# Reordered operand splits with per-part window semaphores, finer convolution waits, and rescheduled early residual loads

A Trainium2 kernel in raw Bass, reviewed for correctness before it was run.

## The reference

~~~python
import numpy as np
import jax
import jax.numpy as jnp
def _softmax(x, axis=-1):
    return jax.nn.softmax(x, axis=axis)
def _gelu(x):
    return jax.nn.gelu(x, approximate=True)
def _silu(x):
    return jax.nn.silu(x)
def _sigmoid(x):
    return jax.nn.sigmoid(x)
def _layernorm(x, axis=-1, eps=1e-05):
    m = jnp.mean(x, axis=axis, keepdims=True)
    v = jnp.var(x, axis=axis, keepdims=True)
    return (x - m) / jnp.sqrt(v + eps)
def _scatter_add(tgt, idx, src, axis=0):
    return tgt.at[idx].add(src)
def _segment_sum(src, seg, n):
    return jax.ops.segment_sum(src, seg, n)
kernel_name = 'mk_conv_seq_d1_conv_nchw256_r4_849ad8'
def setup_inputs(seed: int=0):
    np.random.seed(seed)
    _w = jnp.asarray
    def _rec_inputs():
        import jax
        import jax.numpy as jnp
        _gk = jax.random.key(seed)
        x = -0.0003957 + 1 * jax.random.normal(jax.random.fold_in(_gk, 1), (16, 64, 56, 56), jnp.float32)
        return x
    x = _rec_inputs()
    def _L0_conv_setup():
        import jax, jax.numpy as jnp
        import numpy as np
        EPS = 1e-05
        CG_GROUPS = 4
        CG_ALPHA = 2.0
        def conv3x3(x, w, stride=1):
            return jax.lax.conv_general_dilated(x, w, window_strides=(stride, stride), padding=((1, 1), (1, 1)), dimension_numbers=('NCHW', 'OIHW', 'NCHW'))
        def qconv_cg(x, w, theta):
            cin = x.shape[1]
            base = cin // CG_GROUPS
            yp = conv3x3(x[:, :base], w[:, :base])
            yr = conv3x3(x[:, base:], w[:, base:])
            d = jax.nn.sigmoid(CG_ALPHA * (yp - theta[None, :, None, None]))
            return yp + d * yr
        def bn(x, gamma, beta, mean, var):
            inv = gamma * jax.lax.rsqrt(var + EPS)
            return x * inv[None, :, None, None] + (beta - mean * inv)[None, :, None, None]
        key = jax.random.key(seed)
        k0, k1, k2 = jax.random.split(key, 3)
        C = 64
        x = jax.random.normal(k0, (16, C, 56, 56), jnp.float32)
        scale = 1.0 / np.sqrt(C * 9)
        w_a = jax.random.normal(k1, (C, C, 3, 3), jnp.float32) * scale
        w_b = jax.random.normal(k2, (C, C, 3, 3), jnp.float32) * scale
        z = jnp.zeros((C,), jnp.float32)
        o = jnp.ones((C,), jnp.float32)
        return dict(x=x, w_a=w_a, theta_a=z, gamma_a=o, beta_a=z, mean_a=z, var_a=o, w_b=w_b, theta_b=z, gamma_b=o, beta_b=z, mean_b=z, var_b=o)
    _L0_conv_all = _L0_conv_setup()
    _L0_conv_in = {k: v for k, v in _L0_conv_all.items() if k in ('w_a', 'theta_a', 'gamma_a', 'beta_a', 'mean_a', 'var_a', 'w_b', 'theta_b', 'gamma_b', 'beta_b', 'mean_b', 'var_b')}
    del _L0_conv_all
    return {'x': x, 'L0_conv_w_a': _L0_conv_in['w_a'], 'L0_conv_theta_a': _L0_conv_in['theta_a'], 'L0_conv_gamma_a': _L0_conv_in['gamma_a'], 'L0_conv_beta_a': _L0_conv_in['beta_a'], 'L0_conv_mean_a': _L0_conv_in['mean_a'], 'L0_conv_var_a': _L0_conv_in['var_a'], 'L0_conv_w_b': _L0_conv_in['w_b'], 'L0_conv_theta_b': _L0_conv_in['theta_b'], 'L0_conv_gamma_b': _L0_conv_in['gamma_b'], 'L0_conv_beta_b': _L0_conv_in['beta_b'], 'L0_conv_mean_b': _L0_conv_in['mean_b'], 'L0_conv_var_b': _L0_conv_in['var_b']}
def reference(x, L0_conv_w_a, L0_conv_theta_a, L0_conv_gamma_a, L0_conv_beta_a, L0_conv_mean_a, L0_conv_var_a, L0_conv_w_b, L0_conv_theta_b, L0_conv_gamma_b, L0_conv_beta_b, L0_conv_mean_b, L0_conv_var_b):
    import jax
    import jax.numpy as jnp
    def _L0_conv_ref(x, w_a, theta_a, gamma_a, beta_a, mean_a, var_a, w_b, theta_b, gamma_b, beta_b, mean_b, var_b):
        import jax, jax.numpy as jnp
        import numpy as np
        EPS = 1e-05
        CG_GROUPS = 4
        CG_ALPHA = 2.0
        def conv3x3(x, w, stride=1):
            return jax.lax.conv_general_dilated(x, w, window_strides=(stride, stride), padding=((1, 1), (1, 1)), dimension_numbers=('NCHW', 'OIHW', 'NCHW'))
        def qconv_cg(x, w, theta):
            cin = x.shape[1]
            base = cin // CG_GROUPS
            yp = conv3x3(x[:, :base], w[:, :base])
            yr = conv3x3(x[:, base:], w[:, base:])
            d = jax.nn.sigmoid(CG_ALPHA * (yp - theta[None, :, None, None]))
            return yp + d * yr
        def bn(x, gamma, beta, mean, var):
            inv = gamma * jax.lax.rsqrt(var + EPS)
            return x * inv[None, :, None, None] + (beta - mean * inv)[None, :, None, None]
        h = jax.nn.relu(bn(qconv_cg(x, w_a, theta_a), gamma_a, beta_a, mean_a, var_a))
        h = bn(qconv_cg(h, w_b, theta_b), gamma_b, beta_b, mean_b, var_b)
        return jax.nn.relu(x + h)
    def _gn(v, G=32, eps=1e-05):
        B_, C_, H_, W_ = v.shape
        g = v.reshape(B_, G, C_ // G, H_, W_)
        m = jnp.mean(g, axis=(2, 3, 4), keepdims=True)
        s = jnp.var(g, axis=(2, 3, 4), keepdims=True)
        return ((g - m) / jnp.sqrt(s + eps)).reshape(v.shape)
    def _ln_c(v, eps=1e-06):
        m = jnp.mean(v, axis=1, keepdims=True)
        s = jnp.var(v, axis=1, keepdims=True)
        return (v - m) / jnp.sqrt(s + eps)
    def _ln_t(v, eps=1e-05):
        m = jnp.mean(v, axis=-1, keepdims=True)
        s = jnp.var(v, axis=-1, keepdims=True)
        return (v - m) / jnp.sqrt(s + eps)
    def _to_tokens(v):
        B_, C_, H_, W_ = v.shape
        return v.reshape(B_, C_, H_ * W_).transpose(0, 2, 1)
    def _from_tokens(t, like):
        B_, C_, H_, W_ = like.shape
        return t.transpose(0, 2, 1).reshape(B_, C_, H_, W_)
    x = _L0_conv_ref(x, L0_conv_w_a, L0_conv_theta_a, L0_conv_gamma_a, L0_conv_beta_a, L0_conv_mean_a, L0_conv_var_a, L0_conv_w_b, L0_conv_theta_b, L0_conv_gamma_b, L0_conv_beta_b, L0_conv_mean_b, L0_conv_var_b)
    return x
_drawn_inputs = setup_inputs
def setup_inputs(seed=0):
    import zlib
    import numpy as np
    out = dict(_drawn_inputs(seed))
    spreads = {'L0_conv_theta_a': (0.0, 0.428),
     'L0_conv_gamma_a': (1.0, 0.2),
     'L0_conv_beta_a': (0.0, 0.1),
     'L0_conv_mean_a': (0.0, 0.1),
     'L0_conv_var_a': (1.0, 0.2),
     'L0_conv_theta_b': (0.0, 0.352),
     'L0_conv_gamma_b': (1.0, 0.2),
     'L0_conv_beta_b': (0.0, 0.1),
     'L0_conv_mean_b': (0.0, 0.1),
     'L0_conv_var_b': (1.0, 0.2)}
    factors = {}
    for name, (base, spread) in spreads.items():
        noise = np.random.default_rng([zlib.crc32(name.encode()), seed]).standard_normal(out[name].shape)
        drawn = base * np.exp(spread * noise) if base else spread * noise
        out[name] = jnp.asarray(drawn.astype(out[name].dtype))
    for name, factor in factors.items():
        out[name] = (out[name] * factor).astype(out[name].dtype)
    return out
~~~

## The kernel before

This version passed the check below.

~~~python
from contextlib import ExitStack
import concourse.bass as bass
from concourse import mybir
ALU = mybir.AluOpType
ACT = mybir.ActivationFunctionType
F32 = mybir.dt.float32
F32R = mybir.dt.float32r
P = 128
EPS = 1e-5
ALPHA = 2.0
GROUPS = 4
TAPS = 3
RING = 4
BANK = 512
def gated_conv_pair_kernel(nc, x, w_a, theta_a, gamma_a, beta_a, mean_a, var_a,
                           w_b, theta_b, gamma_b, beta_b, mean_b, var_b, out):
    B, C, H, W = x.shape
    assert 2 * C == P and H % 8 == 0
    BASE = C // GROUPS
    MID = 2 * BASE
    SLOTS = H // 2
    HALF = SLOTS // 2
    BLK = HALF // 2
    N = BLK * W
    PADW = W + 2
    assert N <= BANK and 4 * MID == P and 8 * BASE == P
    with ExitStack() as ctx:
        def sb(name, shape, dt=F32):
            return ctx.enter_context(nc.sbuf_tensor(name, shape, dt))
        def sem(name):
            return ctx.enter_context(nc.semaphore(name))
        x_pair = sb("x_pair", [P, RING * SLOTS * W])
        h_pair = sb("h_pair", [P, SLOTS, W])
        win_mid = [sb(f"win_mid{k}", [P, SLOTS, W]) for k in range(2)]
        win_be = [sb(f"win_be{k}", [P, SLOTS, W]) for k in range(2)]
        mid_hi = [sb(f"mid_hi{k}", [P, SLOTS, PADW], F32R) for k in range(2)]
        mid_lo = [sb(f"mid_lo{k}", [P, SLOTS, PADW], F32R) for k in range(2)]
        base_hl = [sb(f"base_hl{k}", [P, SLOTS, PADW], F32R) for k in range(2)]
        last_lh = [sb(f"last_lh{k}", [P, SLOTS, PADW], F32R) for k in range(2)]
        base_hh = [sb(f"base_hh{k}", [P, SLOTS, PADW], F32R) for k in range(2)]
        last_hh = [sb(f"last_hh{k}", [P, SLOTS, PADW], F32R) for k in range(2)]
        gate = sb("gate", [P, 2, 2, N])
        gated = sb("gated", [P, 2, 2, N])
        mixed = sb("mixed", [P, 2, 2, N])
        rows_out = sb("rows_out", [P, HALF, 2, W])
        w_nat = [sb(f"w_nat{k}", [C, C, TAPS, TAPS]) for k in range(2)]
        SECTIONS = ((BASE, MID), (0, BASE), (C - BASE, BASE))
        w_pad = [[sb(f"w_pad{k}_{t}", [C, TAPS, TAPS + 2, n]) for t, (c0, n) in enumerate(SECTIONS)]
                 for k in range(2)]
        w_hi = [[sb(f"w_hi{k}_{t}", [P, TAPS, P], F32R) for t in range(3)] for k in range(2)]
        w_lo = [[sb(f"w_lo{k}_{t}", [P, TAPS, P], F32R) for t in range(3)] for k in range(2)]
        w_two = [[sb(f"w_two{k}_{t}", [P, P], F32R) for t in range(1, 3)] for k in range(2)]
        ident = sb("ident", [C, C])
        prm_rows = sb("prm_rows", [10, P])
        prm = sb("prm", [P, 2, 5])
        veps = sb("veps", [P, 2])
        rvar = sb("rvar", [P, 2])
        rstd0 = sb("rstd0", [P, 2])
        sq = sb("sq", [P, 2])
        corr = sb("corr", [P, 2])
        rstd = sb("rstd", [P, 2])
        inv = sb("inv", [P, 2])
        mi = sb("mi", [P, 2])
        shift = sb("shift", [P, 2])
        gate_bias = sb("gate_bias", [P, 2])
        psum = ctx.enter_context(nc.psum_tensor("acc", [P, 8, BANK], F32))
        w_landed = [sem(f"w_landed{c}") for c in "ab"]
        prm_landed = sem("prm_landed")
        ident_ready = sem("ident_ready")
        wpad_ready = sem("wpad_ready")
        wt_ready = sem("wt_ready")
        whi_ready = sem("whi_ready")
        wlo_ready = sem("wlo_ready")
        prmdup_ready = sem("prmdup_ready")
        prmT_ready = sem("prmT_ready")
        rvar_ready = sem("rvar_ready")
        rstd0_ready = sem("rstd0_ready")
        prm_chain = sem("prm_chain")
        consts_ready = sem("consts_ready")
        rows_zero = sem("rows_zero")
        cols_zero = sem("cols_zero")
        x_landed = sem("x_landed")
        base_landed = sem("base_landed")
        mid_landed = [sem(f"mid_landed{t}") for t in range(2)]
        be_landed = [sem(f"be_landed{t}") for t in range(2)]
        hi_ready = [sem(f"hi_ready{c}") for c in "ab"]
        lo_ready = [sem(f"lo_ready{c}") for c in "ab"]
        hh_landed = [[sem(f"hh_landed{t}_{g}") for g in range(2)] for t in range(2)]
        spread_started = sem("spread_started")
        wtwo_ready = sem("wtwo_ready")
        yp_ready = [sem(f"yp_ready{c}") for c in "ab"]
        yr_ready = [sem(f"yr_ready{c}") for c in "ab"]
        gate_ready = [sem(f"gate_ready{c}") for c in "ab"]
        gated_ready = [sem(f"gated_ready{c}") for c in "ab"]
        mixed_ready = [sem(f"mixed_ready{c}") for c in "ab"]
        resid_ready = sem("resid_ready")
        h_ready = sem("h_ready")
        out_ready = sem("out_ready")
        out_stored = [sem(f"out_stored{g}") for g in range(2)]
        def halves(i, g):
            return 2 * i + g + 1
        SPLITS = 4
        def splits(i, g, n=SPLITS):
            return 2 * SPLITS * i + SPLITS * g + n
        MID_DMAS, BE_DMAS, HH_DMAS = 4, 8, 2
        def tile_set(k, i):
            turned = isinstance(i, int) and i == (0, B - 1)[k]
            return k if turned else 1 - k
        def landed(k, i, dmas):
            turned = isinstance(i, int) and i == (0, B - 1)[k]
            users = ((1, B)[k] if turned else (i, i + 2)[k])
            by_pool = 4 if dmas == BE_DMAS and k == 1 else 0
            return 16 * (dmas * users - by_pool)
        def user_before(k, i, inner):
            if not on(i, inner, 1, B - 1 + (k == 0)):
                return None if k == 0 else (0, i)
            return None if k == 0 and not on(i, inner, 2, B) else (k, i - 1)
        def x_at(i):
            start = (i % RING) * (SLOTS * W)
            return x_pair[:, bass.ds(start, SLOTS * W)]
        def weight_parts(t):
            U, L = slice(P // 2, P), slice(0, P // 2)
            return ((slice(0, P), slice(0, P)),) if t == 0 else ((L, L), (U, L))
        def half_slots(g):
            return slice(g * HALF, (g + 1) * HALF)
        def banks(g, kind):
            b = 4 * g + 2 * kind
            return psum[:, b:b + 2, 0:N]
        FIRST, LAST = 0, B + 1
        def steps(eng, body):
            body(0)
            body(1)
            with eng.Fori(2, B - 2) as i:
                body(i, True)
            for i in range(B - 2, B + 2):
                body(i)
        def on(i, inner, low, high):
            return inner or low <= i < high
        def load_windows(eng, k, i, take, row_dims=False, parts=range(3)):
            t = tile_set(k, i)
            for part in parts:
                dst, p0, n, c0, landed_in = (
                    (win_mid[t], 0, MID, BASE, mid_landed[t]),
                    (win_be[t], 0, BASE, 0, be_landed[t] if eng is not nc.gpsimd else base_landed),
                    (win_be[t], P // 2, BASE, C - BASE, be_landed[t]))[part]
                for r in range(4):
                    q = (r + 1) % 2
                    off = (r - 1 - q) // 2
                    lo, hi = max(0, -off), min(SLOTS, SLOTS - off)
                    to = dst[p0 + r * n:p0 + (r + 1) * n, lo:hi, :]
                    eng.dma_start(to if row_dims else to.rearrange("c s w -> c (s w)"),
                                  take(q, c0, n, lo + off, hi + off)).then_inc(landed_in, 16)
        def windows_from(pair):
            return lambda q, c0, n, s0, s1: pair[q * C + c0:q * C + c0 + n, s0 * W:s1 * W]
        def wait_windows_split(eng, k, i, inner):
            before = user_before(k, i, inner)
            if before:
                eng.wait_ge(hi_ready[before[0]], splits(before[1], 1))
                eng.wait_ge(lo_ready[before[0]], splits(before[1], 1))
        def pool_helps(i):
            return isinstance(i, int) and i in (0, B - 1)
        h_flat = h_pair[:].rearrange("p s w -> p (s w)")
        block = ctx.enter_context(nc.Block())
        @block.sync
        def _(sp):
            x_rows = x.rearrange("b c (s q) w -> b q c s w", q=2)
            out_rows = out.rearrange("b c (g s) w -> b g c (s w)", g=2)
            def load_x(i):
                for q in range(2):
                    dst = x_at(i)[q * C:(q + 1) * C, :].rearrange("c (s w) -> c s w", w=W)
                    src = x_rows[bass.ds(i, 1), q].rearrange("b c s w -> (b c) s w")
                    sp.dma_start(dst, src).then_inc(x_landed, 16)
            def store(i, g):
                sp.wait_ge(out_ready, 2 * halves(i, g))
                dst = out_rows[bass.ds(i, 1), g].rearrange("b c n -> (b c) n")
                sp.dma_start(dst, rows_out[g * C:(g + 1) * C].rearrange("c s q w -> c (s q w)")
                             ).then_inc(out_stored[g], 16)
            for k, w in enumerate((w_a, w_b)):
                sp.dma_start(w_nat[k][:].rearrange("o i a b -> o (i a b)"),
                             w.rearrange("o i a b -> o (i a b)")).then_inc(w_landed[k], 16)
            sp.wait_ge(rows_zero, 1)
            for i in range(2):
                load_windows(sp, 0, i,
                             lambda q, c0, n, s0, s1: x_rows[i, q, c0:c0 + n, s0:s1], True)
            load_x(2)
            def body(i, inner=False):
                if on(i, inner, 1, B - 1):
                    sp.wait_ge(x_landed, 32 * (i + 2) if inner or i > 1 else 32 * 2)
                    wait_windows_split(sp, 0, i + 1, inner)
                    load_windows(sp, 0, i + 1, windows_from(x_at(i + 1)))
                if not inner and i == 1:
                    load_x(1)
                if on(i, inner, 2, B + 2):
                    store(i - 2, 1)
                if on(i, inner, 1, B - 2):
                    if on(i, inner, 2, B):
                        sp.wait_ge(resid_ready, halves(i - 2, 1))
                    load_x(i + 2)
                if on(i, inner, 0, B):
                    sp.wait_ge(h_ready, halves(i, 1))
                    wait_windows_split(sp, 1, i, inner)
                    load_windows(sp, 1, i, windows_from(h_flat),
                                 parts=(0, 2) if pool_helps(i) else range(3))
                if not inner and i == 0:
                    load_x(0)
                if on(i, inner, 1, B + 1):
                    store(i - 1, 0)
            steps(sp, body)
            for g in range(2):
                sp.wait_ge(out_stored[g], 16 * B)
        @block.gpsimd
        def _(pool):
            nc.gpsimd.memset(ident[:], 0.0).then_inc(ident_ready, 1)
            pool.wait_ge(ident_ready, 1)
            nc.gpsimd.affine_select(out=ident[:], in_=ident[:], compare_op=ALU.not_equal, fill=1.0,
                                    base=0, pattern=[[-1, C]], channel_multiplier=1
                                    ).then_inc(ident_ready, 1)
            rows = [theta_a, gamma_a, beta_a, mean_a, var_a, theta_b, gamma_b, beta_b, mean_b, var_b]
            for n, v in enumerate(rows):
                pool.dma_start(prm_rows[n:n + 1, 0:C], v.rearrange("(a c) -> a c", a=1)
                               ).then_inc(prm_landed, 16)
            def spread(k, i):
                t = tile_set(k, i)
                flat_from = last_lh[t][P // 2:P].rearrange("p s w -> p (s w)").bitcast(F32)
                flat_to = last_hh[t][:].rearrange("p s w -> p (s w)").bitcast(F32)
                for g in range(2):
                    a, z = g * HALF * PADW, (g + 1) * HALF * PADW
                    pool.wait_ge(hi_ready[k], splits(i, g, 3))
                    pool.sem_inc(spread_started, 1)
                    for half in range(2):
                        pool.dma_start(flat_to[half * (P // 2):(half + 1) * (P // 2), a:z - 1],
                                       flat_from[:, a + half:z - 1 + half]
                                       ).then_inc(hh_landed[t][g], 16)
            pool.wait_ge(cols_zero, 1)
            spread(0, 0)
            def body(i, inner=False):
                if on(i, inner, 1, B + 1):
                    spread(1, i - 1)
                if on(i, inner, 0, B - 1):
                    spread(0, i + 1)
                if pool_helps(i):
                    pool.wait_ge(h_ready, halves(i, 1))
                    wait_windows_split(pool, 1, i, False)
                    load_windows(nc.gpsimd, 1, i, windows_from(h_flat), parts=(1,))
            steps(pool, body)
        @block.tensor
        def _(pe):
            pe.wait_ge(ident_ready, 2)
            for k in range(2):
                for t, (c0, n) in enumerate(SECTIONS):
                    pe.wait_ge(wpad_ready, 2 * (3 * k + t + 1))
                    for dx in range(TAPS):
                        for q in range(2):
                            last = pe.transpose(
                                psum[0:4 * n, 4 * k + t, (2 * dx + q) * C:(2 * dx + q + 1) * C],
                                w_pad[k][t][:, dx, 1 - q:5 - q, :].rearrange("o r c -> o (r c)"),
                                ident[:])
                    last.then_inc(wt_ready, 1)
            pe.wait_ge(wtwo_ready, 4)
            def conv(k, i, g):
                taps = range(TAPS)
                t = tile_set(k, i)
                mid_h, mid_l, base, last = mid_hi[t], mid_lo[t], base_hl[t], last_lh[t]
                yp = [(base, w_hi[k][1][:, dx], dx) for dx in taps]
                yp += [(base, w_lo[k][1][:, 2], 2), (base_hh[t], w_two[k][0][:], 0)]
                yr = [(mid_h, w_hi[k][0][:, dx], dx) for dx in taps]
                yr += [(mid_h, w_lo[k][0][:, dx], dx) for dx in taps]
                yr += [(mid_l, w_hi[k][0][:, dx], dx) for dx in taps]
                yr += [(last, w_hi[k][2][:, dx], dx) for dx in taps]
                yr += [(last, w_lo[k][2][:, 2], 2), (last_hh[t], w_two[k][1][:], 0)]
                pe.wait_ge(hi_ready[k], splits(i, g))
                pe.wait_ge(lo_ready[k], splits(i, g))
                for kind, units, done in ((0, yp, yp_ready[k]), (1, yr, yr_ready[k])):
                    for u, (m, w, dx) in enumerate(units):
                        if m is last_hh[t]:
                            pe.wait_ge(hh_landed[t][g], landed(k, i, HH_DMAS))
                        for b in range(2):
                            s0 = g * HALF + b * BLK
                            mm = pe.matmul(psum[:, 4 * g + 2 * kind + b, 0:N], w,
                                           m[:, s0:s0 + BLK, dx:dx + W],
                                           start=(u == 0), stop=(u == len(units) - 1))
                    mm.then_inc(done, 1)
                    if (isinstance(i, int) and (k, i, g, kind) == (0, 0, 0, 0)):
                        pe.wait_ge(prmdup_ready, 1)
                        pe.transpose(psum[:, 7, 0:10], prm_rows[:, :], ident[0:10, 0:10]
                                     ).then_inc(prmT_ready, 1)
            def body(i, inner=False):
                for g in range(2):
                    if on(i, inner, 0, B):
                        if on(i, inner, 2, B):
                            pe.wait_ge(mixed_ready[1], halves(i - 2, g))
                        elif i == 1:
                            pe.wait_ge(mixed_ready[0], halves(0, g))
                        conv(0, i, g)
                        if not inner and i == 0 and g == 0:
                            pe.wait_ge(wtwo_ready, 8)
                            pe.wait_ge(rvar_ready, 1)
                for g in range(2):
                    if on(i, inner, 1, B + 1):
                        if on(i, inner, 0, B):
                            pe.wait_ge(mixed_ready[0], halves(i, g))
                        else:
                            pe.wait_ge(mixed_ready[1], halves(i - 2, g))
                        conv(1, i - 1, g)
            steps(pe, body)
        @block.scalar
        def _(act):
            def weights_hi(k):
                for t in range(3):
                    act.wait_ge(wt_ready, 3 * k + t + 1)
                    for dst, src in weight_parts(t):
                        nc.scalar.activation(w_hi[k][t][dst].rearrange("p t m -> p (t m)"),
                                             psum[src, 4 * k + t, 0:TAPS * P], ACT.Copy
                                             ).then_inc(whi_ready, 1)
            def split_hi(k, i, g, inner, parts=range(SPLITS)):
                s = half_slots(g)
                U, L = slice(P // 2, P), slice(0, P // 2)
                t = tile_set(k, i)
                before = user_before(k, i, inner)
                if 0 in parts and before:
                    act.wait_ge(yr_ready[before[0]], halves(before[1], g))
                for n in parts:
                    if g == 0 and n == 0:
                        act.wait_ge(mid_landed[t], landed(k, i, MID_DMAS))
                    if g == 0 and n == 1:
                        act.wait_ge(be_landed[t], landed(k, i, BE_DMAS))
                        if k == 1 and pool_helps(i):
                            act.wait_ge(base_landed, 64 if i == 0 else 128)
                    dst, src = ((mid_hi[t][:], win_mid[t][:]), (base_hl[t][L], win_be[t][L]),
                                (last_lh[t][U], win_be[t][U]), (base_hh[t][L], win_be[t][L]))[n]
                    nc.scalar.activation(dst[:, s, 1:1 + W], src[:, s, :], ACT.Copy
                                         ).then_inc(hi_ready[k], 1)
            def open_gate(k, i, g):
                act.wait_ge(yp_ready[k], halves(i, g))
                nc.scalar.activation(gate[:, g], banks(g, 0), ACT.Sigmoid, scale=ALPHA,
                                     bias=gate_bias[:, k:k + 1]).then_inc(gate_ready[k], 1)
            def norm_h(i, g, inner):
                act.wait_ge(mixed_ready[0], halves(i, g))
                if on(i, inner, 1, B):
                    act.wait_ge(mid_landed[tile_set(1, i - 1)], landed(1, i - 1, MID_DMAS))
                    act.wait_ge(be_landed[tile_set(1, i - 1)], landed(1, i - 1, BE_DMAS))
                nc.scalar.activation(h_pair[:, half_slots(g), :].rearrange("p (b s) w -> p b (s w)", b=2),
                                     mixed[:, g], ACT.Relu, scale=inv[:, 0:1],
                                     bias=shift[:, 0:1]).then_inc(h_ready, 1)
            def finish(i, g, inner):
                act.wait_ge(resid_ready, halves(i, g))
                if on(i, inner, 1, B):
                    act.wait_ge(out_stored[g], 16 * i)
                for q in range(2):
                    nc.scalar.activation(
                        rows_out[g * C:(g + 1) * C, :, q, :],
                        gated[q * C:(q + 1) * C, g].rearrange("c b (s w) -> c (b s) w", w=W),
                        ACT.Relu, bias=shift[q * C:(q + 1) * C, 1:2]).then_inc(out_ready, 1)
            weights_hi(0)
            act.wait_ge(cols_zero, 1)
            split_hi(0, 0, 0, False)
            weights_hi(1)
            split_hi(0, 0, 1, False)
            act.wait_ge(rvar_ready, 2)
            nc.scalar.activation(rstd0[:], rvar[:], ACT.Sqrt).then_inc(rstd0_ready, 1)
            act.wait_ge(consts_ready, 1)
            def body(i, inner=False):
                a, b = on(i, inner, 0, B), on(i, inner, 1, B + 1)
                if not inner and i == 0:
                    for g in range(2):
                        open_gate(0, 0, g)
                        split_hi(0, 1, g, False)
                        norm_h(0, g, False)
                    return
                for g in range(2):
                    nxt = (1, i - 1, g) if b and (inner or i < B or g) else None
                    if nxt:
                        split_hi(*nxt, inner, range(3))
                    if a:
                        open_gate(0, i, g)
                    if g == 0 and on(i, inner, 2, B + 2):
                        finish(i - 2, 1, inner)
                    if g == 1 and a:
                        norm_h(i, 0, inner)
                    if nxt:
                        split_hi(*nxt, inner, [3])
                for g in range(2):
                    nxt = (0, i + 1, g) if on(i, inner, 1, B - 1) else None
                    if nxt:
                        split_hi(*nxt, inner, range(3))
                    if b:
                        open_gate(1, i - 1, g)
                    if g == 0 and a:
                        norm_h(i, 1, inner)
                    if g == 1 and b:
                        finish(i - 1, 0, inner)
                    if nxt:
                        split_hi(*nxt, inner, [3])
                if not inner and i == B - 1:
                    split_hi(1, i, 0, False)
            steps(act, body)
        @block.vector
        def _(dve):
            for k in range(2):
                for t in (win_mid[k], win_be[k]):
                    for s in (0, SLOTS - 1):
                        last = nc.vector.memset(t[:, s, :], 0.0)
            last.then_inc(rows_zero, 1)
            for k in range(2):
                for t in (mid_hi[k], mid_lo[k], base_hl[k], last_lh[k], base_hh[k]):
                    last = nc.vector.memset(t[:, :, 0:PADW:PADW - 1].bitcast(F32), 0.0)
            last.then_inc(cols_zero, 1)
            for k in range(2):
                dve.wait_ge(w_landed[k], 16)
                for t, (c0, n) in enumerate(SECTIONS):
                    nc.vector.memset(w_pad[k][t][:, :, 0:5:4, :], 0.0).then_inc(wpad_ready, 1)
                    nc.vector.tensor_copy(w_pad[k][t][:, :, 1:4, :],
                                          w_nat[k][:, c0:c0 + n].rearrange("o i a b -> o b a i")
                                          ).then_inc(wpad_ready, 1)
            def weights_lo(k):
                made = 0
                for t in range(3):
                    made += len(weight_parts(t))
                    dve.wait_ge(whi_ready, 5 * k + made)
                    for dst, src in weight_parts(t):
                        hi = w_hi[k][t][dst].rearrange("p t m -> p (t m)")
                        nc.vector.tensor_tensor(w_lo[k][t][dst].rearrange("p t m -> p (t m)"),
                                                psum[src, 4 * k + t, 0:TAPS * P], hi.bitcast(F32),
                                                ALU.subtract).then_inc(wlo_ready, 1)
                dve.wait_ge(wlo_ready, 5 * (k + 1))
                for t in range(1, 3):
                    for h in range(2):
                        part = slice(h * (P // 2), (h + 1) * (P // 2))
                        nc.vector.tensor_copy(w_two[k][t - 1][part], w_lo[k][t][part, h].bitcast(F32)
                                              ).then_inc(wtwo_ready, 1)
            chain = [0]
            def link(ins):
                chain[0] += 1
                ins.then_inc(prm_chain, 1)
                dve.wait_ge(prm_chain, chain[0])
            def batch_norms():
                dve.wait_ge(prmT_ready, 1)
                nc.vector.tensor_copy(prm[:].rearrange("p k n -> p (k n)"), psum[:, 7, 0:10]
                                      ).then_inc(rvar_ready, 1)
                dve.wait_ge(rvar_ready, 1)
                theta, gamma, beta, mean, var = (prm[:, :, n] for n in range(5))
                link(nc.vector.tensor_scalar(veps[:], var, EPS, None, ALU.add))
                nc.vector.reciprocal(rvar[:], veps[:]).then_inc(rvar_ready, 1)
                dve.wait_ge(rstd0_ready, 1)
                link(nc.vector.tensor_tensor(sq[:], rstd0[:], rstd0[:], ALU.mult))
                link(nc.vector.tensor_tensor(corr[:], sq[:], veps[:], ALU.mult))
                link(nc.vector.tensor_scalar(corr[:], corr[:], -0.5, 1.5, ALU.mult, ALU.add))
                link(nc.vector.tensor_tensor(rstd[:], rstd0[:], corr[:], ALU.mult))
                link(nc.vector.tensor_tensor(inv[:], gamma, rstd[:], ALU.mult))
                link(nc.vector.tensor_tensor(mi[:], mean, inv[:], ALU.mult))
                link(nc.vector.tensor_tensor(shift[:], beta, mi[:], ALU.subtract))
                nc.vector.tensor_scalar(gate_bias[:], theta, -ALPHA, None, ALU.mult
                                        ).then_inc(consts_ready, 1)
            def split_lo(k, i, g):
                s = half_slots(g)
                t = tile_set(k, i)
                mid, be = win_mid[t], win_be[t]
                U, L = slice(P // 2, P), slice(0, P // 2)
                for n, (dst, src, hi) in ((1, (mid_lo[t][:], mid[:], mid_hi[t][:])),
                                          (2, (base_hl[t][U], be[L], base_hl[t][L])),
                                          (3, (last_lh[t][L], be[U], last_lh[t][U]))):
                    dve.wait_ge(hi_ready[k], splits(i, g, n))
                    nc.vector.tensor_tensor(dst[:, s, 1:1 + W], src[:, s, :],
                                            hi[:, s, 1:1 + W].bitcast(F32), ALU.subtract
                                            ).then_inc(lo_ready[k], 1)
                nc.vector.tensor_copy(base_hh[t][U, s, 0:W], be[L, s, :]).then_inc(lo_ready[k], 1)
            def mix(k, i, g, inner):
                dve.wait_ge(gate_ready[k], halves(i, g))
                dve.wait_ge(yr_ready[k], halves(i, g))
                if k == 0:
                    if on(i, inner, 2, B):
                        dve.wait_ge(out_ready, 2 * halves(i - 2, g))
                else:
                    if on(i, False, B - 1, B) and not inner:
                        dve.wait_ge(out_ready, 2 * halves(i - 1, g))
                nc.vector.tensor_tensor(gated[:, g], gate[:, g], banks(g, 1), ALU.mult
                                        ).then_inc(gated_ready[k], 1)
                dve.wait_ge(gated_ready[k], halves(i, g))
                if k == 1:
                    dve.wait_ge(h_ready, halves(i + 1, g) if (inner or i + 1 < B) else 2 * B)
                nc.vector.tensor_tensor(mixed[:, g], gated[:, g], banks(g, 0), ALU.add
                                        ).then_inc(mixed_ready[k], 1)
                if k == 1:
                    if isinstance(i, int) and i == 0:
                        dve.wait_ge(x_landed, 32 * 2)
                    dve.wait_ge(mixed_ready[1], halves(i, g))
                    xs = x_at(i).rearrange("p (g b n) -> p g b n", g=2, b=2)[:, g]
                    nc.vector.scalar_tensor_tensor(gated[:, g], mixed[:, g], inv[:, 1:2], xs,
                                                   ALU.mult, ALU.add).then_inc(resid_ready, 1)
            weights_lo(0)
            dve.wait_ge(cols_zero, 1)
            split_lo(0, 0, 0)
            dve.wait_ge(prm_landed, 160)
            nc.vector.tensor_copy(prm_rows[:, C:P], prm_rows[:, 0:C]).then_inc(prmdup_ready, 1)
            weights_lo(1)
            split_lo(0, 0, 1)
            batch_norms()
            def body(i, inner=False):
                a, b = on(i, inner, 0, B), on(i, inner, 1, B + 1)
                if not inner and i == 0:
                    for g in range(2):
                        mix(0, 0, g, False)
                        split_lo(0, 1, g)
                    return
                for g in range(2):
                    if g == 0 and on(i, inner, 2, B + 2):
                        mix(1, i - 2, 1, inner)
                    if g == 1 and a:
                        mix(0, i, 0, inner)
                    if b and (inner or i < B or g):
                        split_lo(1, i - 1, g)
                for g in range(2):
                    if g == 0 and a:
                        mix(0, i, 1, inner)
                    if g == 1 and b:
                        mix(1, i - 1, 0, inner)
                    if on(i, inner, 1, B - 1):
                        split_lo(0, i + 1, g)
                if not inner and i == B - 1:
                    split_lo(1, i, 0)
            steps(dve, body)
_PARAMS = [f"L0_conv_{n}_{c}" for c in "ab" for n in ("w", "theta", "gamma", "beta", "mean", "var")]
_INS = ["x"] + _PARAMS
def kernel(**inputs):
    import numpy as _np
    import concourse.bacc as _bacc
    from concourse import mybir as _mybir
    from concourse.bass_utils import run_bass_kernel_spmd as _run
    nc = _bacc.Bacc("TRN2", target_bir_lowering=False, num_devices=1)
    arrays, args = {}, []
    for name in _INS:
        a = _np.ascontiguousarray(inputs[name])
        arrays[f"in_{name}_dram"] = a
        args.append(nc.dram_tensor(f"in_{name}_dram", a.shape, _mybir.dt.from_np(a.dtype), kind="ExternalInput").ap())
    shape = inputs["x"].shape
    args.append(nc.dram_tensor("out_0_dram", shape, _mybir.dt.from_np(_np.dtype("float32")), kind="ExternalOutput").ap())
    gated_conv_pair_kernel(nc, *args)
    r = _run(nc, [arrays], core_ids=[0])
    return r.results[0]["out_0_dram"]
~~~

## The change

The change lets each convolution start as soon as its base-channel operands are ready, instead of after all four splits. Window loads now go base, middle, last, each part with its own landing semaphore, and the tensor engine waits for `hi_ready` and `lo_ready` part by part. The loads of images 0 and 1 that only the residual add needs move later and get their own `x_early` semaphores. That way the ring's `x_landed` count covers only images 2 onwards, and the next window load is not held up by them.

~~~diff
--- before.py
+++ after.py
@@ -79,11 +79,13 @@
         consts_ready = sem("consts_ready")
         rows_zero = sem("rows_zero")
         cols_zero = sem("cols_zero")
         x_landed = sem("x_landed")
-        base_landed = sem("base_landed")
+        pool_base_landed = sem("pool_base_landed")
+        x_early = [sem(f"x_early{i}") for i in range(2)]
         mid_landed = [sem(f"mid_landed{t}") for t in range(2)]
-        be_landed = [sem(f"be_landed{t}") for t in range(2)]
+        base_landed = [sem(f"base_landed{t}") for t in range(2)]
+        last_landed = [sem(f"last_landed{t}") for t in range(2)]
         hi_ready = [sem(f"hi_ready{c}") for c in "ab"]
         lo_ready = [sem(f"lo_ready{c}") for c in "ab"]
         hh_landed = [[sem(f"hh_landed{t}_{g}") for g in range(2)] for t in range(2)]
         spread_started = sem("spread_started")
@@ -101,17 +103,16 @@
             return 2 * i + g + 1
         SPLITS = 4
         def splits(i, g, n=SPLITS):
             return 2 * SPLITS * i + SPLITS * g + n
-        MID_DMAS, BE_DMAS, HH_DMAS = 4, 8, 2
+        WIN_DMAS, HH_DMAS = 4, 2
         def tile_set(k, i):
             turned = isinstance(i, int) and i == (0, B - 1)[k]
             return k if turned else 1 - k
         def landed(k, i, dmas):
             turned = isinstance(i, int) and i == (0, B - 1)[k]
             users = ((1, B)[k] if turned else (i, i + 2)[k])
-            by_pool = 4 if dmas == BE_DMAS and k == 1 else 0
-            return 16 * (dmas * users - by_pool)
+            return 16 * dmas * users
         def user_before(k, i, inner):
             if not on(i, inner, 1, B - 1 + (k == 0)):
                 return None if k == 0 else (0, i)
             return None if k == 0 and not on(i, inner, 2, B) else (k, i - 1)
@@ -135,15 +136,16 @@
             for i in range(B - 2, B + 2):
                 body(i)
         def on(i, inner, low, high):
             return inner or low <= i < high
-        def load_windows(eng, k, i, take, row_dims=False, parts=range(3)):
+        def load_windows(eng, k, i, take, row_dims=False, parts=("base", "mid", "last")):
             t = tile_set(k, i)
             for part in parts:
-                dst, p0, n, c0, landed_in = (
-                    (win_mid[t], 0, MID, BASE, mid_landed[t]),
-                    (win_be[t], 0, BASE, 0, be_landed[t] if eng is not nc.gpsimd else base_landed),
-                    (win_be[t], P // 2, BASE, C - BASE, be_landed[t]))[part]
+                dst, p0, n, c0, landed_in = {
+                    "base": (win_be[t], 0, BASE, 0,
+                             pool_base_landed if eng is nc.gpsimd else base_landed[t]),
+                    "mid": (win_mid[t], 0, MID, BASE, mid_landed[t]),
+                    "last": (win_be[t], P // 2, BASE, C - BASE, last_landed[t])}[part]
                 for r in range(4):
                     q = (r + 1) % 2
                     off = (r - 1 - q) // 2
                     lo, hi = max(0, -off), min(SLOTS, SLOTS - off)
@@ -164,13 +166,13 @@
         @block.sync
         def _(sp):
             x_rows = x.rearrange("b c (s q) w -> b q c s w", q=2)
             out_rows = out.rearrange("b c (g s) w -> b g c (s w)", g=2)
-            def load_x(i):
+            def load_x(i, done=x_landed):
                 for q in range(2):
                     dst = x_at(i)[q * C:(q + 1) * C, :].rearrange("c (s w) -> c s w", w=W)
                     src = x_rows[bass.ds(i, 1), q].rearrange("b c s w -> (b c) s w")
-                    sp.dma_start(dst, src).then_inc(x_landed, 16)
+                    sp.dma_start(dst, src).then_inc(done, 16)
             def store(i, g):
                 sp.wait_ge(out_ready, 2 * halves(i, g))
                 dst = out_rows[bass.ds(i, 1), g].rearrange("b c n -> (b c) n")
                 sp.dma_start(dst, rows_out[g * C:(g + 1) * C].rearrange("c s q w -> c (s q w)")
@@ -184,13 +186,13 @@
                              lambda q, c0, n, s0, s1: x_rows[i, q, c0:c0 + n, s0:s1], True)
             load_x(2)
             def body(i, inner=False):
                 if on(i, inner, 1, B - 1):
-                    sp.wait_ge(x_landed, 32 * (i + 2) if inner or i > 1 else 32 * 2)
+                    sp.wait_ge(x_landed, 32 * i)
                     wait_windows_split(sp, 0, i + 1, inner)
                     load_windows(sp, 0, i + 1, windows_from(x_at(i + 1)))
                 if not inner and i == 1:
-                    load_x(1)
+                    load_x(0, x_early[0])
                 if on(i, inner, 2, B + 2):
                     store(i - 2, 1)
                 if on(i, inner, 1, B - 2):
                     if on(i, inner, 2, B):
@@ -199,11 +201,11 @@
                 if on(i, inner, 0, B):
                     sp.wait_ge(h_ready, halves(i, 1))
                     wait_windows_split(sp, 1, i, inner)
                     load_windows(sp, 1, i, windows_from(h_flat),
-                                 parts=(0, 2) if pool_helps(i) else range(3))
-                if not inner and i == 0:
-                    load_x(0)
+                                 parts=("mid", "last") if pool_helps(i) else ("base", "mid", "last"))
+                if not inner and i == 1:
+                    load_x(1, x_early[1])
                 if on(i, inner, 1, B + 1):
                     store(i - 1, 0)
             steps(sp, body)
             for g in range(2):
@@ -224,9 +226,9 @@
                 flat_from = last_lh[t][P // 2:P].rearrange("p s w -> p (s w)").bitcast(F32)
                 flat_to = last_hh[t][:].rearrange("p s w -> p (s w)").bitcast(F32)
                 for g in range(2):
                     a, z = g * HALF * PADW, (g + 1) * HALF * PADW
-                    pool.wait_ge(hi_ready[k], splits(i, g, 3))
+                    pool.wait_ge(hi_ready[k], splits(i, g, 4))
                     pool.sem_inc(spread_started, 1)
                     for half in range(2):
                         pool.dma_start(flat_to[half * (P // 2):(half + 1) * (P // 2), a:z - 1],
                                        flat_from[:, a + half:z - 1 + half]
@@ -240,9 +242,9 @@
                     spread(0, i + 1)
                 if pool_helps(i):
                     pool.wait_ge(h_ready, halves(i, 1))
                     wait_windows_split(pool, 1, i, False)
-                    load_windows(nc.gpsimd, 1, i, windows_from(h_flat), parts=(1,))
+                    load_windows(nc.gpsimd, 1, i, windows_from(h_flat), parts=("base",))
             steps(pool, body)
         @block.tensor
         def _(pe):
             pe.wait_ge(ident_ready, 2)
@@ -267,12 +269,17 @@
                 yr += [(mid_h, w_lo[k][0][:, dx], dx) for dx in taps]
                 yr += [(mid_l, w_hi[k][0][:, dx], dx) for dx in taps]
                 yr += [(last, w_hi[k][2][:, dx], dx) for dx in taps]
                 yr += [(last, w_lo[k][2][:, 2], 2), (last_hh[t], w_two[k][1][:], 0)]
-                pe.wait_ge(hi_ready[k], splits(i, g))
-                pe.wait_ge(lo_ready[k], splits(i, g))
                 for kind, units, done in ((0, yp, yp_ready[k]), (1, yr, yr_ready[k])):
                     for u, (m, w, dx) in enumerate(units):
+                        new = u == 0 or m is not units[u - 1][0]
+                        if new and m is not last_hh[t] and m is not mid_l:
+                            n = 2 if kind == 0 else 3 if m is mid_h else 4
+                            pe.wait_ge(hi_ready[k], splits(i, g, n))
+                        if new and m is not last_hh[t] and m is not mid_h:
+                            n = 2 if kind == 0 else 3 if m is mid_l else 4
+                            pe.wait_ge(lo_ready[k], splits(i, g, n))
                         if m is last_hh[t]:
                             pe.wait_ge(hh_landed[t][g], landed(k, i, HH_DMAS))
                         for b in range(2):
                             s0 = g * HALF + b * BLK
@@ -320,15 +327,17 @@
                 if 0 in parts and before:
                     act.wait_ge(yr_ready[before[0]], halves(before[1], g))
                 for n in parts:
                     if g == 0 and n == 0:
-                        act.wait_ge(mid_landed[t], landed(k, i, MID_DMAS))
-                    if g == 0 and n == 1:
-                        act.wait_ge(be_landed[t], landed(k, i, BE_DMAS))
+                        act.wait_ge(base_landed[t], landed(k, i, WIN_DMAS) - (64 if k else 0))
                         if k == 1 and pool_helps(i):
-                            act.wait_ge(base_landed, 64 if i == 0 else 128)
-                    dst, src = ((mid_hi[t][:], win_mid[t][:]), (base_hl[t][L], win_be[t][L]),
-                                (last_lh[t][U], win_be[t][U]), (base_hh[t][L], win_be[t][L]))[n]
+                            act.wait_ge(pool_base_landed, 64 if i == 0 else 128)
+                    if g == 0 and n == 2:
+                        act.wait_ge(mid_landed[t], landed(k, i, WIN_DMAS))
+                    if g == 0 and n == 3:
+                        act.wait_ge(last_landed[t], landed(k, i, WIN_DMAS))
+                    dst, src = ((base_hl[t][L], win_be[t][L]), (base_hh[t][L], win_be[t][L]),
+                                (mid_hi[t][:], win_mid[t][:]), (last_lh[t][U], win_be[t][U]))[n]
                     nc.scalar.activation(dst[:, s, 1:1 + W], src[:, s, :], ACT.Copy
                                          ).then_inc(hi_ready[k], 1)
             def open_gate(k, i, g):
                 act.wait_ge(yp_ready[k], halves(i, g))
@@ -336,10 +345,13 @@
                                      bias=gate_bias[:, k:k + 1]).then_inc(gate_ready[k], 1)
             def norm_h(i, g, inner):
                 act.wait_ge(mixed_ready[0], halves(i, g))
                 if on(i, inner, 1, B):
-                    act.wait_ge(mid_landed[tile_set(1, i - 1)], landed(1, i - 1, MID_DMAS))
-                    act.wait_ge(be_landed[tile_set(1, i - 1)], landed(1, i - 1, BE_DMAS))
+                    act.wait_ge(mid_landed[tile_set(1, i - 1)], landed(1, i - 1, WIN_DMAS))
+                    act.wait_ge(last_landed[tile_set(1, i - 1)], landed(1, i - 1, WIN_DMAS))
+                    act.wait_ge(base_landed[tile_set(1, i - 1)], landed(1, i - 1, WIN_DMAS) - 64)
+                    if not inner and i == 1:
+                        act.wait_ge(pool_base_landed, 64)
                 nc.scalar.activation(h_pair[:, half_slots(g), :].rearrange("p (b s) w -> p b (s w)", b=2),
                                      mixed[:, g], ACT.Relu, scale=inv[:, 0:1],
                                      bias=shift[:, 0:1]).then_inc(h_ready, 1)
             def finish(i, g, inner):
@@ -455,16 +467,19 @@
                 s = half_slots(g)
                 t = tile_set(k, i)
                 mid, be = win_mid[t], win_be[t]
                 U, L = slice(P // 2, P), slice(0, P // 2)
-                for n, (dst, src, hi) in ((1, (mid_lo[t][:], mid[:], mid_hi[t][:])),
-                                          (2, (base_hl[t][U], be[L], base_hl[t][L])),
-                                          (3, (last_lh[t][L], be[U], last_lh[t][U]))):
+                for n, dst, src, hi in ((1, base_hl[t][U], be[L], base_hl[t][L]),
+                                        (2, base_hh[t][U], be[L], None),
+                                        (3, mid_lo[t][:], mid[:], mid_hi[t][:]),
+                                        (4, last_lh[t][L], be[U], last_lh[t][U])):
+                    if hi is None:
+                        nc.vector.tensor_copy(dst[:, s, 0:W], src[:, s, :]).then_inc(lo_ready[k], 1)
+                        continue
                     dve.wait_ge(hi_ready[k], splits(i, g, n))
                     nc.vector.tensor_tensor(dst[:, s, 1:1 + W], src[:, s, :],
                                             hi[:, s, 1:1 + W].bitcast(F32), ALU.subtract
                                             ).then_inc(lo_ready[k], 1)
-                nc.vector.tensor_copy(base_hh[t][U, s, 0:W], be[L, s, :]).then_inc(lo_ready[k], 1)
             def mix(k, i, g, inner):
                 dve.wait_ge(gate_ready[k], halves(i, g))
                 dve.wait_ge(yr_ready[k], halves(i, g))
                 if k == 0:
@@ -481,9 +496,9 @@
                 nc.vector.tensor_tensor(mixed[:, g], gated[:, g], banks(g, 0), ALU.add
                                         ).then_inc(mixed_ready[k], 1)
                 if k == 1:
                     if isinstance(i, int) and i == 0:
-                        dve.wait_ge(x_landed, 32 * 2)
+                        dve.wait_ge(x_early[0], 32)
                     dve.wait_ge(mixed_ready[1], halves(i, g))
                     xs = x_at(i).rearrange("p (g b n) -> p g b n", g=2, b=2)[:, g]
                     nc.vector.scalar_tensor_tensor(gated[:, g], mixed[:, g], inv[:, 1:2], xs,
                                                    ALU.mult, ALU.add).then_inc(resid_ready, 1)
~~~

## The check

The check is the build for the chip, then a run in the instruction-level simulator with its race detector on. The run must end, and the outputs must be finite and agree with the reference within bounds. The ways it can end:

A. it passes
B. a data race: two accesses to the same memory (SBUF, PSUM or DRAM) that nothing orders, a PSUM bank conflict among them
C. a semaphore race: a wait that different increments can meet, or an increment or clear that is not ordered with a wait and can change what the wait sees
D. deadlock or hang: instructions wait on each other for ever, whether the build finds the cycle, the simulator stops, or the run times out
E. NaN or inf turns up in an output or on the way
F. wrong values: finite, but they differ from the reference by more than the check allows
G. a read of memory that was never written or still holds another tile's data, or an access out of bounds
H. the build refuses the kernel: no space, an operand or instruction that the hardware rules do not allow, or a check of the builder such as low-precision accumulation
I. the chip stops the program with an error

## The review, before the run

Numbers used: B=16, SLOTS=28, HALF=14. Set 0 serves conv a image 0 and conv b images 0–14. Set 1 serves conv a images 1–15 and conv b image 15.

**Window semaphores: safe.** Each part adds 64 per use.
- `base_landed[0]` gets 64 from conv a image 0, nothing from conv b image 0 (Pool loads it), then 64 for each of images 1–14. The wait `landed(k, i, WIN_DMAS) - (64 if k else 0)` gives 64·(i+1), which matches.
- `base_landed[1]` reaches 960 at conv a image 15. Conv b image 15 waits for 1024−64=960 plus `pool_base_landed` 128.
- The mid and last counts are both 64·(i+2) for conv b images 0–14 and 64·i for conv a images 1–15, also exact. Every wait asks for the full total in flight.

**Split order: safe.**
- ACT now produces `base_hl` L, `base_hh` L, `mid_hi`, `last_lh` U. DVE produces `base_hl` U, `base_hh` U, `mid_lo`, `last_lh` L.
- PE waits for count 2 on both semaphores for yp, hi 3 for `mid_h`, lo 3 for `mid_l`, and 4/4 for `last`.
- `spread` correctly moves from 3 to 4, since `last_lh` is now the fourth part.
- The unguarded `base_hh` copy follows DVE's wait for hi count 1. That increment comes after ACT's `yr_ready` wait for the tile's previous user, so the overwrite is ordered.

**Deadlock: none found.** Part 3 of `split_hi` sits behind `open_gate`, `norm_h` or `finish`, and DVE now waits for it. In every body, the `mix` those calls need comes earlier in DVE's order than the `split_lo` that waits. In the second half, for example, `mix(0, i, 1)` precedes `split_lo(0, i+1, 0)`. PE needs only splits finished earlier.

**h_pair reuse: safe.** `norm_h` waits for mid, last, base and, at i=1, the Pool load.

**PSUM: safe.** Bank reuse is still guarded by `mixed_ready`, and the first use by `wtwo_ready`/`rvar_ready`. These waits did not move.

**x ring, images 2 onwards: safe.** `sp.wait_ge(x_landed, 32 * i)` covers loads 2..i+1, exactly i loads. DVE's residual read of image j≥2 follows through the window load that SP issued after that wait.

**x ring, image 0: safe.** `load_x(0, x_early[0])` adds 32, and `dve.wait_ge(x_early[0], 32)` precedes the residual of image 0. `load_x(4)` then follows `resid_ready`.

**x ring, image 1: least trust.**
- `load_x(1, x_early[1])` writes ring slot 1 in SP's body 1. No line on any engine waits on `x_early[1]`.
- The reader is `scalar_tensor_tensor(gated[:, g], mixed[:, g], inv[:, 1:2], xs, ...)` with `xs = x_at(1)`. It is reached at loop trip i=2 through `mix(1, i - 1, 0, inner)`. The index there is a register, so `isinstance(i, int) and i == 0` is false and no x wait is emitted.
- The old code had no direct wait there either. But `load_x(1)` incremented `x_landed`, and SP's body 2 waited for 128, meaning loads 2, 0, 1 and 3.
- SP then issued the conv a image 3 windows. ACT split them, and DVE's `split_lo(0, 3, 0)` waited on that split just before `mix(1, 1, 0)`. That chain ordered the read.
- The new body 2 waits only for 64, which is loads 2 and 3. The chain no longer includes image 1.
- `load_x(5)` in body 3 also writes slot 1. It waits for `resid_ready` of image 1, which does not prove that the first load landed, so the two writes are unordered as well.
- Later window DMAs on the same SP queue do not stand in for the wait. The Trainium skill's DMA page says completion is not FIFO per issuing engine and that a consumer must wait for the DMA's own full increment.
- In simulated time the data very likely lands well before the read, so values should be right. The detector should still see a DMA write and a DVE read that nothing orders.

**Numerics, shapes, dtypes:** unchanged. Each accumulation group keeps its order, and no new operand forms appear.

The remaining doubt is whether the detector credits same-queue DMA order.

A 13%, B 79%, C 3%, D 2%, E 0.5%, F 1%, G 0.5%, H 0.5%, I 0.5%

Forecast: B

## The result

The version passed the check.

## Which parts matter

Each of these was run through the same check:

- the change without its part at lines 172 to 192 (from `sp.dma_start(dst, src).then_inc(x_landed, 16)`) of the kernel before: deadlocked ("DeadlockException: Deadlock detected! / simulate(): machine quiescent with 13 timeline(s) still parked — deadlock: /   core 0 I-1631: parked on SemWait { wait: SyncWait { sync_type: semaphore, id: 123, ant_name: Some("base_landed1"), wait_mode: sem_ge_imm, wait_value: Some(128), wait_reg: None }, receive_overhead_ns: 8 }")

## Why

The riskiest place is ring slot 1. `load_x(1, x_early[1])` writes it, and the residual of image 1 reads it in `scalar_tensor_tensor(...)`. No line waits on `x_early[1]`; what remains is an indirect chain.

1. In SP's code, `load_x(1, x_early[1])` stands in body 1. The windows of conv a image 3 are issued in body 2, later on the same queue.
2. ACT's `split_hi(0, 3, 0)` waits for `base_landed[1]` to reach 16·4·3 = 192, which needs those windows. It then waits for `mid_landed[1]`.
3. In ACT's second loop of trip 2 these waits precede `open_gate(1, 1, 0)`, whose `gate_ready[1]` DVE awaits in `mix(1, 1, 0)`. DVE's own `split_lo(0, 3, 0)` also stands before that `mix`.

The read therefore follows the full completion of DMAs queued behind `load_x(1)`. The Trainium skill, in "DMA: Bandwidth & Descriptors", says a DMA's semaphore increment on an SDMA engine lands only after every earlier write from that engine.

By that page's rule for k, the x loads (64 partitions) and the windows (16 or 32 partitions) each use all 16 engines. A full window count then implies that image 1 has landed.

The later write of slot 1 is `load_x(5)` in body 3. It waits for `resid_ready` of image 1, which follows the read and so the same chain.

The pass fits this account. It does not show whether the detector credits queue order or misses the pair for another reason.

Had `load_x(1, x_early[1])` stood behind body 2's window loads, the image-3 counts would say nothing about it (not run).

**Image 0.** `dve.wait_ge(x_early[0], 32)` precedes its first residual half. The second half follows on the same engine.

**The x_landed count.** `sp.wait_ge(x_landed, 32 * i)` needs loads 2 to i+1, which is i loads. That is exactly the number issued by then, up to 448 at i = 14. No other load can fill the count.

The run without the part at lines 172 to 192 shows how tightly this is coupled.
- The old increment, the old wait `32 * 2` and the old `load_x(1)` return, but the load at `i == 0` stays removed.
- In SP's order, only `load_x(2)` stands before body 1's wait for 64, so `x_landed` stops at 32. Every other load, and the image 2 windows, stand behind that wait.
- In ACT's body 1, `split_hi(0, 2, 0)` waits for `base_landed[1]` at 16·4·2 = 128. That is the semaphore and value in the tool message.
- ACT waits for SP's windows, and SP waits for loads that it has not issued itself.

**Window counts.** `base_landed[0]` reaches 64 from conv a image 0 and skips conv b image 0, which Pool loads. The `- 64` makes the waits 64·(i+1), as issued. `base_landed[1]` ends at 960, and conv b image 15 asks for 1024 − 64. Without the `- 64`, ACT would wait for an increment that never comes (not run).

**Split order.** PE asks for 2 on both semaphores for yp, `hi_ready` 3 for `mid_h`, `lo_ready` 3 for `mid_l`, and 4 on both for `last`. The producers run in that order. `spread` moved to `splits(i, g, 4)`; left at 3, it could copy `last_lh` before ACT had written it (not run).

## On a chip

A simulator pass does not show that the unwaited load of image 1 has landed on a chip before DVE reads it. By the skill's DMA page, the strongly ordered semaphore write and k = 16 on both DMAs give that order, while the same page, for a DMA that depends on an earlier one, tells authors to wait on the first DMA's own semaphore. No chip run is shown.

## The review in hindsight

The review found the right place: `x_early[1]` has no waiter. By the DMA page's strongly ordered increments, it went wrong at "The chain no longer includes image 1." and "Later window DMAs on the same SP queue do not stand in for the wait."

It took the page's remark that completion is not FIFO per issuing engine as a general ban. The page's example is a later k = 1 DMA after an earlier k = 16 one. The shapes were not checked: `x_at(i)[q * C:(q + 1) * C, :]` has 64 partitions, and the windows have `n` = 16 or 32. So k is 16 for both, and each later increment is ordered behind the earlier writes of its engine.

The chain from the image-3 windows to `mix(1, 1, 0)` was already written out in the review. By the page's rule it still held, because those windows are issued after `load_x(1, x_early[1])` in SP's code. The unordered pair of writes from `load_x(1)` and `load_x(5)` falls with the same step.

The review did name the remaining doubt, "whether the detector credits same-queue DMA order", but gave A only 13%. Its counts for the windows, splits and `x_landed` agree with the pass.

## What to carry to other kernels

When a DMA's semaphore has no waiter, look for a later DMA on the same queue whose full count the reader does await, and work out k for both from their slowest dims before calling the read unordered. By the skill's DMA page such a count on an SP or ACT queue covers the earlier writes only on the engines the later DMA uses, so a direct wait is the sturdier form. When loads move to another semaphore, recount every wait on the old one: the run with the old wait and increment restored, but the early load gone, deadlocked.
